# A change to a kernel

A Trainium2 kernel in raw Bass. Each change is traced through the code before it is run; then its result is given, and at the end why.

## The inputs

From the reference program:

~~~python
kernel_name = 'mk_recurrent_d1_jaxref_r4_1ab953'
_drawn_inputs = setup_inputs
def setup_inputs(seed: int=0):
    np.random.seed(seed)
    _w = jnp.asarray
    def _L0_attn_setup():
        import jax, jax.numpy as jnp
        import numpy as np
        D_MODEL = 256
        NUM_HEADS = 16
        HEAD_DIM = D_MODEL // NUM_HEADS
        SCALE = float(np.sqrt(HEAD_DIM))
        def _xavier(key, shape):
            fan_out, fan_in = shape
            lim = float(np.sqrt(6.0 / (fan_in + fan_out)))
            return jax.random.uniform(key, shape, jnp.float32, -lim, lim)
        key = jax.random.key(seed)
        kx, kqkv, ko = jax.random.split(key, 3)
        B, T = (2, 512)
        x = jax.random.normal(kx, (B, T, D_MODEL), jnp.float32)
        W_qkv = _xavier(kqkv, (3 * D_MODEL, D_MODEL))
        b_qkv = jnp.zeros((3 * D_MODEL,), jnp.float32)
        W_o = _xavier(ko, (D_MODEL, D_MODEL))
        b_o = jnp.zeros((D_MODEL,), jnp.float32)
        return {'x': x, 'W_qkv': W_qkv, 'b_qkv': b_qkv, 'W_o': W_o, 'b_o': b_o}
    _L0_attn_in = _L0_attn_setup()
    def _L0_ffn_setup():
        import jax, jax.numpy as jnp
        import numpy as np
        E = 16
        K = 4
        NG = 4
        TG = 2
        SCALE = 2.5
        NORM_TOPK = True
        H = 256
        I = 128
        SH_I = I * 2
        B, S = (2, 512)
        key = jax.random.key(seed)
        ks = jax.random.split(key, 9)
        def w(k, shape, fan_in):
            return jax.random.normal(k, shape, jnp.float32) * (1.0 / np.sqrt(fan_in))
        return {'hidden_states': jax.random.normal(ks[0], (B, S, H), jnp.float32), 'gate_w': w(ks[1], (E, H), H), 'gate_bias': jnp.zeros((E,), jnp.float32), 'Wg': w(ks[2], (E, I, H), H), 'Wu': w(ks[3], (E, I, H), H), 'Wd': w(ks[4], (E, H, I), I), 'Ws_g': w(ks[5], (SH_I, H), H), 'Ws_u': w(ks[6], (SH_I, H), H), 'Ws_d': w(ks[7], (H, SH_I), SH_I)}
    _L0_ffn_in = _L0_ffn_setup()
    _d = {'L0_attn_x': _L0_attn_in['x'], 'L0_attn_W_qkv': _L0_attn_in['W_qkv'], 'L0_attn_b_qkv': _L0_attn_in['b_qkv'], 'L0_attn_W_o': _L0_attn_in['W_o'], 'L0_attn_b_o': _L0_attn_in['b_o'], 'L0_ffn_gate_w': _L0_ffn_in['gate_w'], 'L0_ffn_gate_bias': _L0_ffn_in['gate_bias'], 'L0_ffn_Wg': _L0_ffn_in['Wg'], 'L0_ffn_Wu': _L0_ffn_in['Wu'], 'L0_ffn_Wd': _L0_ffn_in['Wd'], 'L0_ffn_Ws_g': _L0_ffn_in['Ws_g'], 'L0_ffn_Ws_u': _L0_ffn_in['Ws_u'], 'L0_ffn_Ws_d': _L0_ffn_in['Ws_d']}
    _x0 = _d['L0_attn_x']
    _d['L0_attn_x'] = jax.random.normal(jax.random.fold_in(jax.random.key(seed), 1), (4, 1024, 256), dtype=_x0.dtype)
    del _x0
    return _d
def setup_inputs(seed=0):
    import zlib
    import numpy as np
    out = dict(_drawn_inputs(seed))
    spreads = {'L0_attn_b_qkv': (0.0, 0.1), 'L0_attn_b_o': (0.0, 0.1), 'L0_ffn_gate_bias': (0.0, 0.1)}
    factors = {}
    for name, (base, spread) in spreads.items():
        noise = np.random.default_rng([zlib.crc32(name.encode()), seed]).standard_normal(out[name].shape)
        drawn = base * np.exp(spread * noise) if base else spread * noise
        out[name] = jnp.asarray(drawn.astype(out[name].dtype))
    for name, factor in factors.items():
        out[name] = (out[name] * factor).astype(out[name].dtype)
    return out
~~~

## The kernel

This version passes the check below. Parts that the changes do not touch are left out, as marked.

~~~python
from contextlib import ExitStack
import concourse.bass as bass
from concourse import mybir
F32 = mybir.dt.float32
F32R = mybir.dt.float32r
BF16 = mybir.dt.bfloat16
ALU = mybir.AluOpType
ACT = mybir.ActivationFunctionType
AX = mybir.AxisListType
P = 128
NB, T, D = 4, 1024, 256
HEADS, HD = 16, 16
N = NB * T
TILES = N // P
TB = T // P
KC = D // P
E, TOPK, NG, TG = 16, 4, 4, 2
EPG = E // NG
I = 128
NE = E + 2
CH = 512
CT = CH // P
CPB = T // CH
HPG = 4
GROUPS = NB * HEADS // HPG
GPB = HEADS // HPG
VW = HD + 1
KT = T // P
PARTS = 3
STACK = 6 * HD
ROWS = STACK + PARTS
EPS = 1e-5
ROUTE_SCALE = 2.5
PRODUCTS = [(0, 0), (1, 0), (2, 0), (0, 1), (1, 1), (0, 2)]
def ds(start, size):
    return bass.ds(start, size)
class Link:
    def __init__(self, eng, sem, start=0):
        self.eng, self.sem, self.start, self.n = eng, sem, start, 0
    def put(self, ins):
        ins.then_inc(self.sem, 1)
        self.n += 1
    def wait(self):
        self.eng.wait_ge(self.sem, self.start + self.n)
    def __call__(self, ins):
        self.put(ins)
        self.wait()
def project_and_ffn(nc, t, scr, xg, ident):
    with ExitStack() as ctx:
        sb = lambda name, shape, dt=F32: ctx.enter_context(nc.sbuf_tensor(name, shape, dt))
        sem = lambda name: ctx.enter_context(nc.semaphore(name))
        wqk32 = sb("wqk32", [P, KC, 2 * D])
        wqk = [sb(f"wqk{i}", [P, KC, 2 * D], F32R) for i in range(2)]
        wvg = sb("wvg_sb", [P, KC, D + E])
        bqk = sb("bqk_sb", [P, 4])
# ... lines 56 to 60 left out
        xTb = sb("xTb", [P, KC, T])
        xT = [sb(f"xT{i}", [P, KC, N], F32R) for i in range(2)]
        qk32 = sb("qk32", [P, 2, CH])
        rest = sb("rest", [P, 2, CH])
        parts = sb("parts", [P, 2, PARTS, CH], BF16)
        vst = sb("vst", [P, GPB, KT, HPG, VW])
        logit = sb("logit", [P, TILES, E])
        score = sb("score", [P, TILES, E])
        sfc = sb("sfc", [P, TILES, E])
        beats = sb("beats", [P, TILES, E])
        rank = sb("rank", [P, TILES, E])
        cw = sb("cw", [P, NE, TILES])
        top = sb("top", [P, 7, TILES, NG])
        wsum = sb("wsum", [P, TILES])
        WG, WU, WD = 0, KC * I, 2 * KC * I
        we32 = sb("we32", [P, 2, 2 * KC * I + D])
        we = [sb(f"we{i}", [P, 2, 2 * KC * I + D], F32R) for i in range(2)]
        sg = sb("sg", [P, 2, CH])
        act32 = sb("act32", [P, 2, CH])
        act = [sb(f"act{i}", [P, 2, CH], F32R) for i in range(2)]
        gu = ctx.enter_context(nc.psum_tensor("gu", [P, 4, 512], F32))
        yy = ctx.enter_context(nc.psum_tensor("yy", [P, 4, 512], F32))
        PASSES = [(0, 0), (1, 0), (0, 1)]
        x_first, x_rest, w_in = sem("x_first"), sem("x_rest"), sem("w_in")
        ident_zero, ident_ready = sem("ident_zero"), sem("ident_ready")
        dve_link = sem("dve_link")
        wqk_high, wqk_ready = sem("wqk_high"), sem("wqk_ready")
# ... lines 88 to 91 left out
        xT_high, xT_ready = sem("xT_high"), sem("xT_ready")
        v_ready, v_copied = sem("v_ready"), sem("v_copied")
        v_stored = sem("v_stored")
        qk_ready, qk_copied = sem("qk_ready"), sem("qk_copied")
        rest_ready, mid_ready, split_done = sem("rest_ready"), sem("mid_ready"), sem("split_done")
        parts_stored = [sem(f"parts_stored{i}") for i in range(2)]
        sig_ready, cw_ready = sem("sig_ready"), sem("cw_ready")
        we_in = [sem(f"we_in{i}") for i in range(2)]
        we_high = sem("we_high")
        we_ready = sem("we_ready")
        g_ready, u_ready = sem("g_ready"), sem("u_ready")
        silu_done, act_done = sem("silu_done"), sem("act_done")
        act_high, act_low = sem("act_high"), sem("act_low")
        y_ready, y_added = sem("y_ready"), sem("y_added")
        block = ctx.enter_context(nc.Block())
# ... lines 107 to 113 stand in the diff
            sp.dma_start(xg[:, 0:TB, :], xv[:, 0:TB, :]).then_inc(x_first, 16)
            sp.dma_start(wvg[:], t["wvg"]).then_inc(w_in, 16)
            sp.dma_start(bqk[:], t["bqk"]).then_inc(w_in, 16)
# ... lines 117 to 152 stand in the diff
            pool.wait_ge(ident_zero, 1)
            nc.gpsimd.affine_select(out=ident[:], in_=ident[:], compare_op=ALU.not_equal, fill=1.0, base=0,
                                    pattern=[[-1, P]], channel_multiplier=1).then_inc(ident_ready, 1)
            pool.sem_inc(xT_ready, 2)
# ... lines 157 to 187 stand in the diff
                for half in range(CPB):
                    a.wait_ge(t_done, 2 * b + half + 2)
# ... lines 190 to 242 stand in the diff
            LN_LINKS = 12
            def layernorm(b):
                link = Link(v, dve_link, b * LN_LINKS)
                for k in range(TB):
                    ins = nc.vector.bn_stats(stats[:, k, :], xg[:, b * TB + k, :])
                link(ins)
                even, odd = stats[:, :, 0:3], stats[:, :, 3:6]
                link.put(nc.vector.tensor_tensor(ln[:, 0], even[:, :, 1], odd[:, :, 1], ALU.add))
                link.put(nc.vector.tensor_tensor(ln[:, 1], even[:, :, 1], odd[:, :, 1], ALU.subtract))
                link(nc.vector.tensor_tensor(ln[:, 2], even[:, :, 2], odd[:, :, 2], ALU.add))
                link.put(nc.vector.scalar_tensor_tensor(ln[:, 5], ln[:, 1], 0.25, ln[:, 1], ALU.mult, ALU.mult))
                link.put(nc.vector.tensor_scalar(ln[:, 6], ln[:, 2], 1.0 / D, EPS, ALU.mult, ALU.add))
                link(nc.vector.tensor_scalar(ln[:, 0], ln[:, 0], 0.5, None, ALU.mult))
                nc.vector.tensor_tensor(ln[:, 4], ln[:, 5], ln[:, 6], ALU.add).then_inc(var_ready, 1)
                v.wait_ge(std_ready, b + 1)
                link(nc.vector.reciprocal(ln[:, 5], ln[:, 3]))
                link(nc.vector.tensor_tensor(ln[:, 6], ln[:, 5], ln[:, 5], ALU.mult))
                link(nc.vector.tensor_tensor(ln[:, 6], ln[:, 6], ln[:, 4], ALU.mult))
                link(nc.vector.tensor_scalar(ln[:, 6], ln[:, 6], -0.5, 1.5, ALU.mult, ALU.add))
                link(nc.vector.tensor_tensor(ln[:, 7], ln[:, 5], ln[:, 6], ALU.mult))
                for k in range(TB):
                    row = xg[:, ds(b * TB + k, 1), :].rearrange("p a d -> p (a d)")
                    ins = nc.vector.tensor_scalar(row, row, ln[:, 0, k:k + 1], ln[:, 7, k:k + 1],
                                                  ALU.subtract, ALU.mult)
# ... lines 267 to 274 stand in the diff
                s4 = sfc[:].rearrange("p t (g e) -> p t g e", e=EPG)
                link.put(nc.vector.tensor_tensor(top[:, 0], s4[:, :, :, 0], s4[:, :, :, 1], ALU.max))
                link.put(nc.vector.tensor_tensor(top[:, 1], s4[:, :, :, 0], s4[:, :, :, 1], ALU.min))
                link.put(nc.vector.tensor_tensor(top[:, 2], s4[:, :, :, 2], s4[:, :, :, 3], ALU.max))
                link(nc.vector.tensor_tensor(top[:, 3], s4[:, :, :, 2], s4[:, :, :, 3], ALU.min))
                link.put(nc.vector.tensor_tensor(top[:, 4], top[:, 0], top[:, 2], ALU.max))
                link.put(nc.vector.tensor_tensor(top[:, 5], top[:, 0], top[:, 2], ALU.min))
                link(nc.vector.tensor_tensor(top[:, 6], top[:, 1], top[:, 3], ALU.max))
# ... lines 283 to 298 stand in the diff
                link.wait()
                link(nc.vector.tensor_scalar(top[:, 4], top[:, 3], -1.0, 3.0e38, ALU.add, ALU.mult))
                b3 = top[:, 3].unsqueeze(3).broadcast_to([P, TILES, NG, EPG])
                b4 = top[:, 4].unsqueeze(3).broadcast_to([P, TILES, NG, EPG])
# ... lines 303 to 309 stand in the diff
                link.wait()
                link(nc.vector.tensor_tensor(rank[:], beats[:], score[:], ALU.mult))
                link(nc.vector.tensor_reduce(wsum[:], rank[:], AX.X, ALU.add))
# ... lines 313 to 379 stand in the diff
                    turned = yy if half == 0 else gu
                    for k in range(CT):
                        for c in range(KC):
# ... lines 383 to 439 stand in the diff
        sem = lambda name: ctx.enter_context(nc.semaphore(name))
        ident16 = sb("ident16", [P, P], BF16)
        qs = sb("qs", [P, 3, HPG, T], BF16)
        ks = sb("ks", [P, 3, HPG, T], BF16)
# ... lines 444 to 453 left out
        sp_ = ctx.enter_context(nc.psum_tensor("s_rows", [P, 2, T], F32))
        xp = ctx.enter_context(nc.psum_tensor("s_cols", [P, 2, CH], F32))
        pv = ctx.enter_context(nc.psum_tensor("pv", [P, CH], F32))
        mp = ctx.enter_context(nc.psum_tensor("turned", [P, CH], F32))
        ident16_ready = sem("ident16_ready")
        const_ready = sem("const_ready")
        stack_in = [sem(f"stack_in{u}") for u in range(3)]
# ... lines 461 to 464 left out
        turned, turned_read = sem("turned_ready"), sem("turned_read")
# ... lines 466 to 469 left out
        dve_link = sem("dve_link2")
        block = ctx.enter_context(nc.Block())
        STEPS = 2 * KT
        UNITS = HPG * TB
        SHARE = [3, 2, 3, 2, 3, 2, 3, 2, 3, 2, 3, 2, 2, 0, 0, 0]
# ... lines 475 to 480 stand in the diff
            return [0, 1, 3, 4][hd]
        def turn_of_out(qh):
            return [2, 5][qh]
        LOOPS = (GROUPS - 1) // 3
        assert LOOPS * 3 == GROUPS - 1
        @block.sync
        def _(sp):
# ... lines 488 to 497 stand in the diff
                load(u, u)
            sp.dma_start(xin[:], t["x"].rearrange("(t p) d -> p t d", p=P)).then_inc(x_in, 16)
            with sp.Fori(0, LOOPS - 1) as it:
                for u in range(3):
                    sp.wait_ge(pv_done, STEPS * (3 * it + u + 1) + 2)
                    load(3 * it + u + 3, u)
            sp.wait_ge(pv_done, STEPS * (GROUPS - 3) + 2)
            load(GROUPS - 1, 0)
            sp.wait_ge(x_in, 16)
        @block.gpsimd
        def _(pool):
            nc.gpsimd.memset(ks[STACK:ROWS].rearrange("r u j t -> r (u j t)"), -1.0).then_inc(const_ready, 1)
            pool.wait_ge(const_ready, 3)
            pool.sem_inc(mx_split, 2)
            def split(G, hd):
                i, head = hd % 2, G * HPG + hd
                pool.wait_ge(row_max, G * UNITS + (hd + 1) * TB + 2)
                if isinstance(G, int) and G == 0:
                    if hd >= 2:
                        pool.wait_ge(turned, hd - 1)
                elif hd >= 2:
                    pool.wait_ge(turned, PROLOGUE_TURNS + TURNS * (G - 1) + turn_of_rows(hd - 2) + 1)
                else:
                    pool.wait_ge(turned, PROLOGUE_TURNS + TURNS * (G - 1))
# ... lines 522 to 533 left out
        def _(a):
            a.sem_inc(exp_done, 2)
            a.sem_inc(pv_copied, 1)
            def rows(G, u, hd, use):
                a.wait_ge(turned, use + 1)
                if not (isinstance(G, int) and G == 0 and hd == 0):
                    a.wait_ge(rows_in, 16 * (G * HPG + hd))
# ... lines 541 to 545 left out
            def copy_pv(G, qh):
                r = 2 * G + qh
                a.wait_ge(pv_done, (r + 1) * KT + 2)
                nc.scalar.copy(oT[:, qh], pv[:]).then_inc(pv_copied, 1)
# ... lines 550 to 610 left out
        def _(pe):
            pe.sem_inc(pv_done, 2)
            pe.wait_ge(const_ready, 3)
            pe.wait_ge(ident16_ready, 1)
            def unit(G, u, n):
                hd, k = n // TB, n % TB
                pe.wait_ge(row_max, G * UNITS + n + 1)
                for kh in range(T // CH):
                    ins = nc.tensor.matmul(sp_[:, n % 2, kh * CH:(kh + 1) * CH],
                                           qs[0:STACK, u, hd, k * P:(k + 1) * P],
                                           ks[0:STACK, u, hd, kh * CH:(kh + 1) * CH], start=True, stop=True)
                ins.then_inc(s_ready, 1)
            def turn_rows(G, hd, use):
                pe.wait_ge(mx_split, G * HPG + hd + 1 + 2)
                pe.wait_ge(turned_read, use + 1)
                nc.tensor.transpose(mp[0:PARTS * TB, 0:P // 2].bitcast(BF16),
                                    mparts[:, hd % 2].rearrange("p s k -> p (s k)"), ident16[:])\
                    .then_inc(turned, 1)
            def turn_out(G, qh, use):
                pe.wait_ge(pv_copied, 2 * G + qh + 2)
                pe.wait_ge(turned_read, use + 1)
                for k in range(CT):
                    ins = nc.tensor.transpose(mp[:, k * P:(k + 1) * P], oT[:, qh, k * P:(k + 1) * P], ident[:])
                ins.then_inc(turned, 1)
            def scores(G, u, s, j):
                qh, k = s // KT, s % KT
                pe.wait_ge(exp_done, G * (STEPS * HPG) + s * HPG + j + 1)
                ins = nc.tensor.matmul(xp[:, j % 2], ks[0:ROWS, u, j, k * P:(k + 1) * P],
                                       qs[0:ROWS, u, j, qh * CH:(qh + 1) * CH], start=True, stop=True)
                ins.then_inc(x_ready, 1)
                return ins
            def values(G, u, s):
                qh, k = s // KT, s % KT
                pe.wait_ge(exp_done, G * (STEPS * HPG) + s * HPG + HPG + 2)
                if k == 0:
                    pe.wait_ge(pv_copied, 2 * G + qh + 1)
                for j in range(HPG):
                    ins = nc.tensor.matmul(pv[32 * j:32 * j + VW, :], vg[:, u, k, j, :],
                                           prob[:, (s % 2) * HPG + j], start=(k == 0), stop=(k == KT - 1))
                ins.then_inc(pv_done, 1)
            def group(G, u, it, ahead):
                use = PROLOGUE_TURNS + TURNS * G
                pe.wait_ge(rows_in, 16 * HPG * (G + 1))
# ... lines 654 to 660 stand in the diff
                    scores(G, u, s, 1)
                    for k in range(3):
                        if k == 1:
                            if s % KT:
# ... lines 665 to 671 left out
                    if s % KT == KT - 1:
                        values(G, u, s)
                    if s == OUT_AT:
                        turn_out(G, 0, use + (turn_of_out(0) if ahead else 0))
# ... lines 676 to 682 stand in the diff
                if hd:
                    turn_rows(0, hd - 1, hd - 1)
            turn_rows(0, HPG - 1, HPG - 1)
            with pe.Fori(0, LOOPS) as it:
# ... lines 687 to 689 left out
def project_out(nc, t, xg, o_all, xin, ident):
    with ExitStack() as ctx:
        sb = lambda name, shape, dt=F32: ctx.enter_context(nc.sbuf_tensor(name, shape, dt))
        sem = lambda name: ctx.enter_context(nc.semaphore(name))
# ... lines 694 to 699 left out
        tp = ctx.enter_context(nc.psum_tensor("tp", [P, 2, KC, CH], F32))
        spj = ctx.enter_context(nc.psum_tensor("spj", [P, 2, CT, D], F32))
        w_in = sem("wo_in")
# ... lines 703 to 709 left out
        CHUNKS = N // CH
        @block.sync
        def _(sp):
            sp.dma_start(wo[:], t["wo"]).then_inc(w_in, 16)
            sp.dma_start(bo[:], t["bo"].to_broadcast([P, D])).then_inc(w_in, 16)
            for c in range(CHUNKS):
                sp.wait_ge(res_ready, c + 1)
                sp.dma_start(ov[c], res[:, c % 2]).then_inc(stored[c % 2], 16)
            for s in stored:
                sp.wait_ge(s, 16 * CHUNKS // 2)
        @block.gpsimd
        def _(pool):
            for c in range(CHUNKS):
                pool.wait_ge(s_biased, c + 1)
                pool.wait_ge(gate_ready, c + 1)
                nc.gpsimd.tensor_tensor(res[:, c % 2], res[:, c % 2], gate[:, c % 2], ALU.mult).then_inc(gated, 1)
        @block.scalar
        def _(a):
# ... lines 728 to 736 left out
            for c in range(CHUNKS):
# ... lines 738 to 743 left out
                nc.scalar.copy(oT[:, c % 2, 0], tp[:, c % 2, 0]).then_inc(oT_act, 1)
# ... lines 745 to 747 left out
        def _(v):
            v.wait_ge(w_in, 32)
# ... lines 750 to 768 left out
        def _(pe):
            def turn(c):
# ... lines 771 to 774 left out
                for k in range(CT):
                    for h in range(KC):
                        ins = nc.tensor.transpose(tp[:, c % 2, h, k * P:(k + 1) * P],
                                                  heads[:, c % 2, k, h * P:(h + 1) * P], ident[:])
                ins.then_inc(t_done, 1)
            pe.wait_ge(w_in, 32)
            turn(0)
            for c in range(CHUNKS):
# ... lines 783 to 788 left out
                for k in range(CT):
                    for h in range(KC):
                        ins = nc.tensor.matmul(spj[:, c % 2, k], oT[:, c % 2, h, k * P:(k + 1) * P], wo[:, h, :],
                                               start=(h == 0), stop=(h == KC - 1))
                ins.then_inc(s_ready, 1)
def build(nc, t):
    with ExitStack() as ctx:
# ... lines 796 to 802 stand in the diff
        o_all = ctx.enter_context(nc.sbuf_tensor("o_all", [P, GROUPS, TB, HPG * HD], F32))
        xin = ctx.enter_context(nc.sbuf_tensor("xin", [P, TILES, D], F32))
        x_in = ctx.enter_context(nc.semaphore("x_in"))
        attention(nc, t, scr, o_all, xin, ident, x_in)
        project_out(nc, t, xg, o_all, xin, ident)
def kernel(**inputs):
    import numpy as np
    import concourse.bacc as bacc
    from concourse.bass_utils import run_bass_kernel_spmd
    a = {k[3:]: np.asarray(v) for k, v in inputs.items()}
# ... lines 813 to 821 stand in the diff
        "wvg": by_contraction(np.concatenate([a["attn_W_qkv"][2 * D:], a["ffn_gate_w"]])),
        "bqk": np.ascontiguousarray(a["attn_b_qkv"][0:2 * D].reshape(4, P).T),
        "bv": a["attn_b_qkv"][2 * D:].reshape(1, D),
# ... lines 825 to 835 left out
~~~

## The check

Each version is built for the chip and then run in the instruction-level simulator with its race detector on. The run must end, and the outputs must be finite and agree with the reference within bounds. A version can fail by a data race, a semaphore race, a deadlock, NaN or inf, wrong values, a read of memory that it has not written, or a refusal by the build. The simulator fills memory that was never written with NaN and refuses most reads of bytes that still belong to an earlier tile. The race detector takes semaphore waits and drains, with what follows from them, as order. Queue order serves between TensorE's matmuls and transposes, except in the row-tile case below; on another engine it does not order a compute instruction's write after an earlier compute instruction's read, whatever the distance. It also counts as data races, when nothing orders them, two engines on one PSUM bank and 32-partition quadrant, reads included; two matmuls from different row tiles of one tiling mode into one bank and quadrant; and two Pool instructions in which different Q7 cores both read or both write the same 16 partitions, the cores being counted from each operand's start partition. A wait on an engine's compute instruction covers its earlier compute instructions. Most reads of SBUF or PSUM bytes last written under another tensor's name are refused, padding included.

## Change 1, to the kernel above

~~~diff
--- before.py
+++ after.py
@@ -107,7 +107,13 @@
         CHUNKS = N // CH
         PAIRS = NE // 2
         PAIR_STEPS = 2 * CHUNKS
+        STEPS = PAIRS * PAIR_STEPS
         SPLIT_AT = 2
+        QK_AT = {4 * m + 1: m for m in range(4)}
+        def v_bank(k):
+            return (yy, gu)[k % 4 // 2][:, 2 + k % 2]
+        def tile_of(c):
+            return (c % NB * CPB + c // NB) * CT
         @block.sync
         def _(sp):
             xv = t["x"].rearrange("(t p) d -> p t d", p=P)
@@ -117,36 +123,45 @@
             sp.dma_start(bv[:], t["bv"].to_broadcast([P, D])).then_inc(w_in, 16)
             sp.dma_start(gbias[:], t["gbias"].to_broadcast([P, E])).then_inc(w_in, 16)
             for b in range(1, NB):
+                if b > 1:
+                    sp.wait_ge(x_rest, 16 * (b - 1))
                 sp.dma_start(xg[:, b * TB:(b + 1) * TB, :], xv[:, b * TB:(b + 1) * TB, :]).then_inc(x_rest, 16)
-            sp.dma_start(wqk32[:], t["wqk"]).then_inc(w_in, 16)
-            for i in range(2):
-                sp.dma_start(we32[:, i], t["we"][i]).then_inc(we_in[i], 16)
+                if b == 1:
+                    sp.dma_start(wqk32[:], t["wqk"]).then_inc(w_in, 16)
+                    for i in range(2):
+                        sp.dma_start(we32[:, i], t["we"][i]).then_inc(we_in[i], 16)
             sp.sem_inc(v_stored, 16)
             for s in parts_stored:
                 sp.sem_inc(s, 32)
             with sp.Fori(0, NB) as b:
-                sp.wait_ge(v_copied, TB * b + TB + 2)
+                sp.wait_ge(v_copied, TB * b + TB + 4)
                 sp.dma_start(scr["v"][ds(b * GPB, GPB)].rearrange("g p n -> p g n"),
                              vst[:].rearrange("p g k j w -> p g (k j w)")).then_inc(v_stored, 16)
-            with sp.Fori(0, NB) as b:
-                for n in range(2 * 4):
-                    half, m = n // 4, n % 4
-                    sp.wait_ge(split_done, 8 * b + n + 1)
-                    for i in range(2):
-                        group = GPB * b + (m % 2) * 2 + i
-                        sp.dma_start(
-                            scr["qk"][ds(group, 1), m // 2].rearrange("a s r t -> r (a s) t")[
-                                :, :, half * CH:(half + 1) * CH],
-                            parts[64 * i:64 * i + 64, n % 2],
-                        ).then_inc(parts_stored[n % 2], 16)
-            with sp.Fori(1, PAIRS) as pair:
+            def load_expert(pair, i):
+                sp.wait_ge(we_ready, 2 * pair + i + 1)
+                sp.dma_start(we32[:, i], t["we"][ds(2 * pair + i, 1)].rearrange("a p n -> p (a n)"))\
+                    .then_inc(we_in[i], 16)
+            def store_parts(pair, m):
+                sp.wait_ge(split_done, 4 * (pair - 1) + m + 1)
                 for i in range(2):
-                    sp.wait_ge(we_ready, 2 * pair + i + 1)
-                    sp.dma_start(we32[:, i], t["we"][ds(2 * pair + i, 1)].rearrange("a p n -> p (a n)"))\
-                        .then_inc(we_in[i], 16)
+                    sp.dma_start(
+                        scr["qk"][ds(GPB * (pair - 1) + (m % 2) * 2 + i, 1), m // 2].rearrange(
+                            "a s r t -> r (a s) t"),
+                        parts[64 * i:64 * i + 64, m % 2],
+                    ).then_inc(parts_stored[m % 2], 16)
+            load_expert(1, 0)
+            load_expert(1, 1)
+            with sp.Fori(1, PAIRS - 1) as pair:
+                load_expert(pair + 1, 0)
+                store_parts(pair, 0)
+                load_expert(pair + 1, 1)
+                for m in range(1, 4):
+                    store_parts(pair, m)
+            for m in range(4):
+                store_parts(PAIRS - 1, m)
             sp.wait_ge(v_stored, 16 + 16 * NB)
             for s in parts_stored:
-                sp.wait_ge(s, 32 + 4 * 32 * NB)
+                sp.wait_ge(s, 32 + 2 * 32 * CHUNKS)
         @block.gpsimd
         def _(pool):
             nc.gpsimd.memset(ident[:], 0.0).then_inc(ident_zero, 1)
@@ -157,31 +172,41 @@
             with pool.Fori(0, NB) as b:
                 for half in range(CPB):
                     pool.wait_ge(xT_high, 2 * b + half + 1)
-                    cols = ds(b * T + half * CH, CH)
+                    cols = ds((half * NB + b) * CH, CH)
                     nc.gpsimd.tensor_tensor(xT[1][:, :, cols], xTb[:, :, half * CH:(half + 1) * CH],
                                             xT[0][:, :, cols].bitcast(F32), ALU.subtract).then_inc(xT_ready, 1)
-            with pool.Fori(0, NB) as b:
-                for n in range(2 * 4):
-                    k = 8 * b + n
-                    pool.wait_ge(qk_copied, k + 1 + 4)
-                    nc.gpsimd.tensor_tensor(rest[:, n % 2], qk32[:, n % 2], parts[:, n % 2, 0], ALU.subtract)\
-                        .then_inc(rest_ready, 1)
-                    pool.wait_ge(mid_ready, k + 1)
-                    nc.gpsimd.tensor_tensor(parts[:, n % 2, 2], rest[:, n % 2], parts[:, n % 2, 1], ALU.subtract)\
-                        .then_inc(split_done, 1)
-            with pool.Fori(0, PAIRS) as pair:
+            def ffn_pair(pair, first=False):
                 for q in range(PAIR_STEPS):
-                    pool.wait_ge(act_high, pair * PAIR_STEPS + q + 1)
-                    nc.gpsimd.tensor_tensor(act[1][:, q % 2], act32[:, q % 2], act[0][:, q % 2].bitcast(F32),
-                                            ALU.subtract).then_inc(act_low, 1)
+                    n = pair * PAIR_STEPS + q
+                    if not (first and q == 0):
+                        pool.wait_ge(act_high, n)
+                        h = (q - 1) % 2
+                        nc.gpsimd.tensor_tensor(act[1][:, h], act32[:, h], act[0][:, h].bitcast(F32),
+                                                ALU.subtract).then_inc(act_low, 1)
+                    if not first and q - 1 in QK_AT:
+                        m = QK_AT[q - 1]
+                        pool.wait_ge(qk_copied, 4 * (pair - 1) + m + 1 + 2)
+                        nc.gpsimd.tensor_tensor(rest[:, m % 2], qk32[:, m % 2], parts[:, m % 2, 0], ALU.subtract)\
+                            .then_inc(rest_ready, 1)
+                    if not first and q - 2 in QK_AT:
+                        m = QK_AT[q - 2]
+                        pool.wait_ge(mid_ready, 4 * (pair - 1) + m + 1)
+                        nc.gpsimd.tensor_tensor(parts[:, m % 2, 2], rest[:, m % 2], parts[:, m % 2, 1],
+                                                ALU.subtract).then_inc(split_done, 1)
+            ffn_pair(0, first=True)
+            with pool.Fori(1, PAIRS) as pair:
+                ffn_pair(pair)
+            pool.wait_ge(act_high, STEPS)
+            nc.gpsimd.tensor_tensor(act[1][:, 1], act32[:, 1], act[0][:, 1].bitcast(F32), ALU.subtract)\
+                .then_inc(act_low, 1)
         @block.scalar
         def _(a):
-            a.sem_inc(qk_copied, 4)
-            a.sem_inc(silu_done, 2)
-            with a.Fori(0, NB) as b:
+            a.sem_inc(qk_copied, 2)
+            a.sem_inc(silu_done, 1)
+            def std(b):
                 a.wait_ge(var_ready, b + 1)
                 nc.scalar.activation(ln[:, 3], ln[:, 4], ACT.Sqrt).then_inc(std_ready, 1)
-            with a.Fori(0, NB) as b:
+            def turned_x(b, last):
                 a.wait_ge(xn_ready, b + 1)
                 a.wait_ge(t_done, 2 * b + 1)
                 nc.scalar.copy(xnb[:], xg[:, ds(b * TB, TB), :]).then_inc(xnb_ready, 1)
@@ -190,53 +215,60 @@
                     a.wait_ge(xT_ready, 2 * b + half + 1)
                     turned = yy[:, 0:KC, :] if half == 0 else gu[:, 0:KC, :]
                     nc.scalar.copy(xTb[:, :, half * CH:(half + 1) * CH], turned).then_inc(xTb_ready, 1)
-                    nc.scalar.copy(xT[0][:, :, ds(b * T + half * CH, CH)], turned).then_inc(xT_high, 1)
-            a.wait_ge(w_in, 80)
-            nc.scalar.copy(wqk[0][:], wqk32[:]).then_inc(wqk_high, 1)
-            a.wait_ge(v_copied, TILES + 2)
-            nc.scalar.activation(score[:], logit[:], ACT.Sigmoid).then_inc(sig_ready, 1)
-            with a.Fori(0, NB) as b:
-                for n in range(2 * 4 + 1):
-                    k = 8 * b + n
-                    if n < 8:
-                        a.wait_ge(qk_ready, k + 1)
-                        a.wait_ge(parts_stored[n % 2], 32 * (4 * b + n // 2 + 1))
-                        nc.scalar.activation(qk32[:, n % 2], gu[:, n % 4], ACT.Identity,
-                                             bias=bqk[:, n % 4:n % 4 + 1])
-                        nc.scalar.activation(parts[:, n % 2, 0], gu[:, n % 4], ACT.Identity,
-                                             bias=bqk[:, n % 4:n % 4 + 1]).then_inc(qk_copied, 1)
-                    if n > 0:
-                        a.wait_ge(rest_ready, k)
-                        nc.scalar.copy(parts[:, (n - 1) % 2, 1], rest[:, (n - 1) % 2]).then_inc(mid_ready, 1)
+                    nc.scalar.copy(xT[0][:, :, ds((half * NB + b) * CH, CH)], turned).then_inc(xT_high, 1)
+                    if half == 0 and not last:
+                        std(b + 1)
+            std(0)
+            with a.Fori(0, NB - 1) as b:
+                turned_x(b, False)
+            turned_x(NB - 1, True)
             def high_weights(pair, i):
                 a.wait_ge(we_in[i], 16 * (pair + 1))
                 if not (isinstance(pair, int) and pair == 0 and i == 0):
                     a.wait_ge(y_ready, (2 * pair + i - 1) * CHUNKS + 2)
                 nc.scalar.copy(we[0][:, i], we32[:, i]).then_inc(we_high, 1)
-            def ffn_pair(pair, last):
-                for q in range(PAIR_STEPS + 1):
+            high_weights(0, 0)
+            a.wait_ge(w_in, 80)
+            nc.scalar.copy(wqk[0][:], wqk32[:]).then_inc(wqk_high, 1)
+            a.wait_ge(v_copied, TILES + 4)
+            nc.scalar.activation(score[:], logit[:], ACT.Sigmoid).then_inc(sig_ready, 1)
+            def ffn_pair(pair, first=False, last=False):
+                for q in range(PAIR_STEPS):
                     n = pair * PAIR_STEPS + q
                     if q == SPLIT_AT:
                         high_weights(pair, 1)
                     if q == CHUNKS + SPLIT_AT and not last:
                         high_weights(pair + 1, 0)
-                    if q > 0:
+                    if not (first and q == 0):
                         a.wait_ge(act_done, n + 2)
                         a.wait_ge(y_ready, n)
                         nc.scalar.copy(act[0][:, (q - 1) % 2], act32[:, (q - 1) % 2]).then_inc(act_high, 1)
-                    if q < PAIR_STEPS:
-                        a.wait_ge(g_ready, n + 1)
-                        a.wait_ge(act_done, n + 1)
-                        nc.scalar.activation(sg[:, q % 2], gu[:, q % 2], ACT.Silu).then_inc(silu_done, 1)
-            high_weights(0, 0)
-            with a.Fori(0, PAIRS - 1) as pair:
-                ffn_pair(pair, False)
-            ffn_pair(PAIRS - 1, True)
+                    if not first and q - 1 in QK_AT:
+                        m = QK_AT[q - 1]
+                        a.wait_ge(qk_ready, 4 * (pair - 1) + m + 1)
+                        a.wait_ge(parts_stored[m % 2], 32 * (2 * (pair - 1) + m // 2 + 1))
+                        nc.scalar.activation(qk32[:, m % 2], gu[:, 2 + m % 2], ACT.Identity, bias=bqk[:, m:m + 1])
+                        nc.scalar.activation(parts[:, m % 2, 0], gu[:, 2 + m % 2], ACT.Identity,
+                                             bias=bqk[:, m:m + 1]).then_inc(qk_copied, 1)
+                    if not first and q - 2 in QK_AT:
+                        m = QK_AT[q - 2]
+                        a.wait_ge(rest_ready, 4 * (pair - 1) + m + 1)
+                        nc.scalar.copy(parts[:, m % 2, 1], rest[:, m % 2]).then_inc(mid_ready, 1)
+                    a.wait_ge(g_ready, n + 1)
+                    a.wait_ge(act_done, n + 1)
+                    nc.scalar.activation(sg[:, q % 2], gu[:, 0], ACT.Silu).then_inc(silu_done, 1)
+            ffn_pair(0, first=True)
+            with a.Fori(1, PAIRS - 1) as pair:
+                ffn_pair(pair)
+            ffn_pair(PAIRS - 1, last=True)
+            a.wait_ge(act_done, STEPS + 2)
+            a.wait_ge(y_ready, STEPS)
+            nc.scalar.copy(act[0][:, 1], act32[:, 1]).then_inc(act_high, 1)
         @block.vector
         def _(v):
             nc.vector.memset(vst[:], 1.0)
-            nc.vector.memset(cw[:, E:NE, :], 1.0)
-            v.sem_inc(v_copied, 2)
+            nc.vector.memset(cw[:, 0:2, :], 1.0).then_inc(cw_ready, 1)
+            v.sem_inc(v_copied, 4)
             v.sem_inc(act_done, 2)
             v.sem_inc(y_added, 2)
             v.sem_inc(we_ready, 2)
@@ -267,8 +299,12 @@
                 ins.then_inc(xn_ready, 1)
                 v.wait_ge(xn_ready, b + 1)
                 assert link.n == LN_LINKS, link.n
-            def route():
-                link = Link(v, dve_link, LN_LINKS * NB)
+            def add_rank(link, vals, cmp, count, width, d):
+                n = width - d
+                link(nc.vector.tensor_tensor(cmp[:, :, 0:n], vals[:, :, 0:n], vals[:, :, d:width], ALU.is_ge))
+                link(nc.vector.tensor_tensor(count[:, :, d:width], count[:, :, d:width], cmp[:, :, 0:n], ALU.add))
+                link(nc.vector.tensor_tensor(count[:, :, 0:n], count[:, :, 0:n], cmp[:, :, 0:n], ALU.subtract))
+            def route_groups(link):
                 v.wait_ge(sig_ready, 1)
                 link(nc.vector.tensor_tensor(sfc[:], score[:], gbias[:].unsqueeze(1).broadcast_to([P, TILES, E]),
                                              ALU.add))
@@ -283,16 +319,8 @@
                 link(nc.vector.tensor_tensor(top[:, 5], top[:, 5], top[:, 6], ALU.max))
                 link.put(nc.vector.memset(top[:, 1], 0.0))
                 link(nc.vector.tensor_tensor(top[:, 0], top[:, 4], top[:, 5], ALU.add))
-                def add_ranks(vals, cmp, count, width):
-                    for d in range(1, width):
-                        n = width - d
-                        link(nc.vector.tensor_tensor(cmp[:, :, 0:n], vals[:, :, 0:n], vals[:, :, d:width],
-                                                     ALU.is_ge))
-                        link(nc.vector.tensor_tensor(count[:, :, d:width], count[:, :, d:width],
-                                                     cmp[:, :, 0:n], ALU.add))
-                        link(nc.vector.tensor_tensor(count[:, :, 0:n], count[:, :, 0:n], cmp[:, :, 0:n],
-                                                     ALU.subtract))
-                add_ranks(top[:, 0], top[:, 2], top[:, 1], NG)
+                for d in range(1, NG):
+                    add_rank(link, top[:, 0], top[:, 2], top[:, 1], NG, d)
                 for g in range(NG):
                     link.put(nc.vector.tensor_scalar(top[:, 3, :, g:g + 1], top[:, 1, :, g:g + 1],
                                                      float(TG - (NG - 1 - g)), None, ALU.is_lt))
@@ -303,7 +331,7 @@
                 link(nc.vector.tensor_tensor(s4, s4, b3, ALU.mult))
                 link.put(nc.vector.memset(rank[:], 0.0))
                 link(nc.vector.tensor_tensor(s4, s4, b4, ALU.add))
-                add_ranks(sfc[:], beats[:], rank[:], E)
+            def route_weights(link):
                 for e in range(E):
                     link.put(nc.vector.tensor_scalar(beats[:, :, e:e + 1], rank[:, :, e:e + 1],
                                                      float(TOPK - (E - 1 - e)), None, ALU.is_lt))
@@ -313,67 +341,78 @@
                 link(nc.vector.tensor_scalar(wsum[:], wsum[:], 1e-20, None, ALU.add))
                 link(nc.vector.reciprocal(wsum[:], wsum[:]))
                 link(nc.vector.tensor_scalar(wsum[:], wsum[:], ROUTE_SCALE, None, ALU.mult))
-                nc.vector.tensor_tensor(cw[:, 0:E, :].rearrange("p e t -> p t e"), rank[:],
+                nc.vector.tensor_tensor(cw[:, 2:NE, :].rearrange("p e t -> p t e"), rank[:],
                                         wsum[:].unsqueeze(2).broadcast_to([P, TILES, E]), ALU.mult)\
                     .then_inc(cw_ready, 1)
-            v.wait_ge(x_first, 16)
-            layernorm(0)
-            v.wait_ge(x_rest, 16 * (NB - 1))
-            with v.Fori(1, NB) as b:
-                layernorm(b)
-            v.wait_ge(w_in, 80)
-            with v.Fori(0, NB) as b:
+            def value(b):
                 v.wait_ge(v_stored, 16 * b + 16)
                 for k in range(TB):
+                    bank = v_bank(k)
                     v.wait_ge(v_ready, TB * b + k + 1)
                     nc.vector.tensor_tensor(
                         vst[:, :, k, :, 0:HD],
-                        yy[:, 2 + k % 2, 0:D].rearrange("p (g j d) -> p g j d", g=GPB, j=HPG),
+                        bank[:, 0:D].rearrange("p (g j d) -> p g j d", g=GPB, j=HPG),
                         bv[:].rearrange("p (g j d) -> p g j d", g=GPB, j=HPG), ALU.add)
                     nc.vector.tensor_copy(logit[:, ds(b * TB + k, 1), :].rearrange("p a e -> p (a e)"),
-                                          yy[:, 2 + k % 2, D:D + E]).then_inc(v_copied, 1)
-            v.wait_ge(wqk_high, 1)
-            nc.vector.tensor_tensor(wqk[1][:], wqk32[:], wqk[0][:].bitcast(F32), ALU.subtract)\
-                .then_inc(wqk_ready, 1)
-            route()
+                                          bank[:, D:D + E]).then_inc(v_copied, 1)
+            v.wait_ge(x_first, 16)
+            layernorm(0)
+            with v.Fori(0, NB - 1) as b:
+                v.wait_ge(x_rest, 16 * b + 16)
+                layernorm(b + 1)
+                v.wait_ge(w_in, 80)
+                value(b)
+            value(NB - 1)
             def low_weights(pair, i):
                 v.wait_ge(we_high, 2 * pair + i + 1)
                 nc.vector.tensor_tensor(we[1][:, i], we32[:, i], we[0][:, i].bitcast(F32), ALU.subtract)\
                     .then_inc(we_ready, 1)
-            def ffn_pair(pair, last):
-                for q in range(PAIR_STEPS + 1):
+            def add_y(pair, q):
+                n = pair * PAIR_STEPS + q
+                v.wait_ge(y_ready, n + 2)
+                v.wait_ge(y_added, n - 1 + 2)
+                c, h = (q - 1) % CHUNKS, (q - 1) % 2
+                for k in range(CT):
+                    tile = tile_of(c) + k
+                    ins = nc.vector.scalar_tensor_tensor(
+                        xg[:, tile, :], yy[:, 2 * h + k // 2, (k % 2) * D:(k % 2 + 1) * D],
+                        cw[:, ds(2 * pair + (q - 1) // CHUNKS, 1), tile], xg[:, tile, :], ALU.mult, ALU.add)
+                ins.then_inc(y_added, 1)
+            def ffn_pair(pair, link=None, last=False):
+                for q in range(PAIR_STEPS):
                     n = pair * PAIR_STEPS + q
                     if q == SPLIT_AT:
                         low_weights(pair, 1)
                     if q == CHUNKS + SPLIT_AT and not last:
                         low_weights(pair + 1, 0)
-                    if q < PAIR_STEPS:
-                        v.wait_ge(silu_done, n + 1 + 2)
-                        v.wait_ge(u_ready, n + 1)
-                        v.wait_ge(y_ready, n + 1)
-                        nc.vector.tensor_tensor(act32[:, q % 2], sg[:, q % 2], gu[:, 2 + q % 2], ALU.mult)\
-                            .then_inc(act_done, 1)
-                    if q > 0:
-                        v.wait_ge(cw_ready, 1)
-                        v.wait_ge(y_ready, n + 2)
-                        v.wait_ge(y_added, n - 1 + 2)
-                        c, i, h = (q - 1) % CHUNKS, (q - 1) // CHUNKS, (q - 1) % 2
-                        for k in range(CT):
-                            tile = c * CT + k
-                            ins = nc.vector.scalar_tensor_tensor(
-                                xg[:, tile, :], yy[:, 2 * h + k // 2, (k % 2) * D:(k % 2 + 1) * D],
-                                cw[:, ds(2 * pair + i, 1), tile], xg[:, tile, :], ALU.mult, ALU.add)
-                        ins.then_inc(y_added, 1)
+                    v.wait_ge(silu_done, n + 1 + 1)
+                    v.wait_ge(u_ready, n + 1)
+                    v.wait_ge(y_ready, n + 1)
+                    nc.vector.tensor_tensor(act32[:, q % 2], sg[:, q % 2], gu[:, 1], ALU.mult)\
+                        .then_inc(act_done, 1)
+                    if not (link and q == 0):
+                        add_y(pair, q)
+                    if link and q > 0:
+                        add_rank(link, sfc[:], beats[:], rank[:], E, q)
             low_weights(0, 0)
-            with v.Fori(0, PAIRS - 1) as pair:
-                ffn_pair(pair, False)
-            ffn_pair(PAIRS - 1, True)
+            v.wait_ge(wqk_high, 1)
+            nc.vector.tensor_tensor(wqk[1][:], wqk32[:], wqk[0][:].bitcast(F32), ALU.subtract)\
+                .then_inc(wqk_ready, 1)
+            link = Link(v, dve_link, LN_LINKS * NB)
+            route_groups(link)
+            v.wait_ge(cw_ready, 1)
+            ffn_pair(0, link)
+            route_weights(link)
+            v.wait_ge(cw_ready, 2)
+            with v.Fori(1, PAIRS - 1) as pair:
+                ffn_pair(pair)
+            ffn_pair(PAIRS - 1, last=True)
+            add_y(PAIRS, 0)
         @block.tensor
         def _(pe):
             pe.sem_inc(t_done, 1)
             pe.sem_inc(y_ready, 2)
             pe.wait_ge(ident_ready, 1)
-            pe.wait_ge(w_in, 80)
             with pe.Fori(0, NB) as b:
                 pe.wait_ge(xnb_ready, b + 1)
                 for half in range(CPB):
@@ -383,57 +422,59 @@
                             ins = nc.tensor.transpose(turned[:, c, k * P:(k + 1) * P],
                                                       xnb[:, half * CT + k, c * P:(c + 1) * P], ident[:])
                     ins.then_inc(t_done, 1)
+                pe.wait_ge(w_in, 80)
                 for k in range(TB):
                     if k % CT == 0:
                         pe.wait_ge(xTb_ready, 2 * b + k // CT + 1)
                     pe.wait_ge(v_copied, TB * b + k + 1)
                     for c in range(KC):
-                        ins = nc.tensor.matmul(yy[:, 2 + k % 2, 0:D + E], xTb[:, c, k * P:(k + 1) * P],
+                        ins = nc.tensor.matmul(v_bank(k)[:, 0:D + E], xTb[:, c, k * P:(k + 1) * P],
                                                wvg[:, c, :], start=(c == 0), stop=(c == KC - 1))
                     ins.then_inc(v_ready, 1)
                 pe.wait_ge(xT_high, 2 * b + 2)
+            pe.wait_ge(v_copied, TILES + 4)
             pe.wait_ge(xT_ready, 2 * NB + 2)
-            pe.wait_ge(wqk_ready, 1)
-            def three_pass(out, weights, w_cols, c_rhs):
+            def three_pass(out, weights, rhs):
                 n = 0
                 for c in range(KC):
                     for wp, xp in PASSES:
-                        ins = nc.tensor.matmul(out, weights(wp, c), c_rhs(xp, c), start=(n == 0),
+                        ins = nc.tensor.matmul(out, weights(wp, c), rhs(xp, c), start=(n == 0),
                                                stop=(n == KC * len(PASSES) - 1))
                         n += 1
                 return ins
-            with pe.Fori(0, NB) as b:
-                for n in range(2 * 4):
-                    half, m = n // 4, n % 4
-                    pe.wait_ge(qk_copied, 8 * b + n + 1)
-                    three_pass(gu[:, n % 4], lambda wp, c: wqk[wp][:, c, m * P:(m + 1) * P], None,
-                               lambda xp, c: xT[xp][:, c, ds(b * T + half * CH, CH)]).then_inc(qk_ready, 1)
-            pe.wait_ge(qk_copied, 8 * NB + 4)
-            def ffn_pair(pair):
-                for q in range(PAIR_STEPS + 1):
+            def ffn_pair(pair, first=False):
+                for q in range(PAIR_STEPS):
                     n = pair * PAIR_STEPS + q
-                    if q % CHUNKS == 0 and q < PAIR_STEPS:
+                    if q % CHUNKS == 0:
                         pe.wait_ge(we_ready, 2 * pair + q // CHUNKS + 1 + 2)
-                    if q < PAIR_STEPS:
-                        c0, i = q % CHUNKS * CH, q // CHUNKS
-                        for at, bank, free, ready in ((WG, 0, silu_done, g_ready), (WU, 2, act_done, u_ready)):
-                            pe.wait_ge(free, n + 1)
-                            three_pass(gu[:, bank + q % 2],
-                                       lambda wp, c: we[wp][:, i, at + c * I:at + (c + 1) * I], None,
-                                       lambda xp, c: xT[xp][:, c, c0:c0 + CH]).then_inc(ready, 1)
-                    if q > 0:
-                        pe.wait_ge(act_low, n)
-                        pe.wait_ge(y_added, n)
-                        h, i = (q - 1) % 2, (q - 1) // CHUNKS
-                        for k in range(CT):
-                            for m, (wp, ap) in enumerate(PASSES):
-                                ins = nc.tensor.matmul(yy[:, 2 * h + k // 2, (k % 2) * D:(k % 2 + 1) * D],
-                                                       act[ap][:, h, k * P:(k + 1) * P], we[wp][:, i, WD:WD + D],
-                                                       start=(m == 0), stop=(m == len(PASSES) - 1))
-                        ins.then_inc(y_ready, 1)
-            with pe.Fori(0, PAIRS - 1) as pair:
+                    c0, i = q % CHUNKS * CH, q // CHUNKS
+                    for at, bank, free, count, ready in ((WG, 0, silu_done, n + 1, g_ready),
+                                                         (WU, 1, act_done, n + 2, u_ready)):
+                        pe.wait_ge(free, count)
+                        three_pass(gu[:, bank], lambda wp, c: we[wp][:, i, at + c * I:at + (c + 1) * I],
+                                   lambda xp, c: xT[xp][:, c, c0:c0 + CH]).then_inc(ready, 1)
+                    if not first and q in QK_AT:
+                        m = QK_AT[q]
+                        pe.wait_ge(qk_copied, 4 * (pair - 1) + m + 1)
+                        three_pass(gu[:, 2 + m % 2], lambda wp, c: wqk[wp][:, c, m * P:(m + 1) * P],
+                                   lambda xp, c: xT[xp][:, c, ds((pair - 1) * CH, CH)]).then_inc(qk_ready, 1)
+                    if not (first and q == 0):
+                        down(n, q)
+            def down(n, q):
+                pe.wait_ge(act_low, n)
+                pe.wait_ge(y_added, n)
+                h, i = (q - 1) % 2, (q - 1) // CHUNKS % 2
+                for k in range(CT):
+                    for m, (wp, ap) in enumerate(PASSES):
+                        ins = nc.tensor.matmul(yy[:, 2 * h + k // 2, (k % 2) * D:(k % 2 + 1) * D],
+                                               act[ap][:, h, k * P:(k + 1) * P], we[wp][:, i, WD:WD + D],
+                                               start=(m == 0), stop=(m == len(PASSES) - 1))
+                ins.then_inc(y_ready, 1)
+            ffn_pair(0, first=True)
+            pe.wait_ge(wqk_ready, 1)
+            with pe.Fori(1, PAIRS) as pair:
                 ffn_pair(pair)
-            ffn_pair(PAIRS - 1)
+            down(STEPS, 0)
 def attention(nc, t, scr, o_all, xin, ident, x_in):
     with ExitStack() as ctx:
         sb = lambda name, shape, dt=F32: ctx.enter_context(nc.sbuf_tensor(name, shape, dt))
@@ -475,6 +516,7 @@
         UNIT_AT = {0: (0, 0, 0), 2: (1, 0, 1), 3: (1, 1, 1)}
         TURN_AT = {4: 0, 8: 1, 11: 2, 14: 3}
         OUT_AT = 9
+        STACK_DMAS = 2 * len(PRODUCTS) * CPB
         TURNS = HPG + 2
         PROLOGUE_TURNS = HPG
         def turn_of_rows(hd):
@@ -488,10 +530,12 @@
             def load(G, u):
                 for i, (qp, kp) in enumerate(PRODUCTS):
                     for side, dst, part in ((0, qs, qp), (1, ks, kp)):
-                        sp.dma_start(
-                            dst[i * HD:(i + 1) * HD, u],
-                            scr["qk"][ds(G, 1), side, part].rearrange("a (j d) t -> d (a j) t", j=HPG),
-                        ).then_inc(stack_in[u], 16)
+                        for half in range(CPB):
+                            sp.dma_start(
+                                dst[i * HD:(i + 1) * HD, u, :, half * CH:(half + 1) * CH],
+                                scr["qk"][ds(half * GROUPS + G, 1), side, part].rearrange(
+                                    "a (j d) t -> d (a j) t", j=HPG),
+                            ).then_inc(stack_in[u], 16)
                 sp.dma_start(vg[:, u].rearrange("p k j w -> p (k j w)"),
                              scr["v"][ds(G, 1)].rearrange("a p n -> p (a n)")).then_inc(v_in[u], 16)
             for u in range(3):
@@ -654,7 +698,7 @@
                 pe.wait_ge(v_in[u], 16 * (it + 1))
                 un = (u + 1) % 3
                 if ahead:
-                    pe.wait_ge(stack_in[un], 16 * 12 * (it + (2 if un == 0 else 1)))
+                    pe.wait_ge(stack_in[un], STACK_DMAS * 16 * (it + (2 if un == 0 else 1)))
                 n = 0
                 for s in range(STEPS):
                     scores(G, u, s, 0)
@@ -676,7 +720,7 @@
                     if ahead and s in TURN_AT:
                         turn_rows(G + 1, TURN_AT[s], use + turn_of_rows(TURN_AT[s]))
                 turn_out(G, 1, use + (turn_of_out(1) if ahead else 1))
-            pe.wait_ge(stack_in[0], 16 * 12)
+            pe.wait_ge(stack_in[0], STACK_DMAS * 16)
             for hd in range(HPG):
                 for k in range(TB):
                     unit(0, 0, hd * TB + k)
@@ -796,7 +840,7 @@
         xg = ctx.enter_context(nc.sbuf_tensor("xg", [P, TILES, D], F32))
         ident = ctx.enter_context(nc.sbuf_tensor("ident", [P, P], F32))
         scr = {
-            "qk": nc.dram_tensor("qk_parts", [GROUPS, 2, PARTS, HPG * HD, T], BF16).ap(),
+            "qk": nc.dram_tensor("qk_parts", [CPB * GROUPS, 2, PARTS, HPG * HD, CH], BF16).ap(),
             "v": nc.dram_tensor("v_ones", [GROUPS, P, KT * HPG * VW], F32).ap(),
         }
         project_and_ffn(nc, t, scr, xg, ident)
@@ -813,9 +857,9 @@
     def by_contraction(w):
         return np.ascontiguousarray(w.T.reshape(KC, P, -1).transpose(1, 0, 2))
     def experts(w, shared):
-        w = np.concatenate([w, shared.reshape(-1, I, D)])
+        w = np.concatenate([shared.reshape(-1, I, D), w])
         return w.transpose(0, 2, 1).reshape(-1, KC, P, I).transpose(0, 2, 1, 3).reshape(-1, P, KC * I)
-    wd = np.concatenate([a["ffn_Wd"].transpose(0, 2, 1), a["ffn_Ws_d"].T.reshape(-1, I, D)])
+    wd = np.concatenate([a["ffn_Ws_d"].T.reshape(-1, I, D), a["ffn_Wd"].transpose(0, 2, 1)])
     arrays = {
         "x": a["attn_x"].reshape(N, D),
         "wqk": by_contraction(a["attn_W_qkv"][0:2 * D]),
~~~

### Trace

1. Hunks in order.
 - Constants: `STEPS = 144`, `QK_AT = {1:0, 5:1, 9:2, 13:3}`, `v_bank`, `tile_of`.
 - SP: `x_rest` loads are chained, wqk/we loads come earlier, expert loads interleave with part stores, and `v_copied`/`parts_stored` counts change.
 - Pool: xT columns become half-major, and the qk split moves into `ffn_pair`.
 - ACT: `std`/`turned_x`, qk inside the FFN, gate bank gu0 alone.
 - DVE: layernorm, `value`, routing and FFN are interleaved; shared experts take `cw[0:2]`.
 - PE: four value banks, qk inside the FFN, `down`.
 - Attention: two loads per product and side, 24 DMAs. DRAM: `qk_parts` is [32,2,3,64,512]. Host: shared experts first.

2. Input semaphores. `w_in` gets wvg, bqk, bv, gbias and wqk: 5 × 16 = 80, and wqk is issued at b=1 before any SP wait. `x_rest`: SP waits 16(b-1) before load b, so one load is in flight; DVE waits 16b+16 before `layernorm(b+1)`, which is exactly that load.

3. Value banks. k=0,1 go to yy2, yy3; k=2,3 to gu2, gu3. `v_copied` starts at 4. PE waits 8b+k+1: k=0 needs 1, and k=4 needs 5, meaning copy 0 is done, the last user of yy2. For b=3, k=7 the wait is 32, so copies 0 to 27 are done, and index 27 is the same bank as 31. Transposes use banks 0:2, so no bank is shared with ACT's copies. SP's 8b+8+4 and ACT's 32+4 are full counts.

4. Can layernorm and values deadlock? DVE runs `layernorm(b+1)` before `value(b)` and waits `std_ready` b+2. ACT gives that after half 0 of `turned_x(b)`, needing `var_ready` b+2 (DVE issues it just before waiting) and `t_done` 2b+2 from PE's first transpose set. PE does both transpose sets before any wait on `v_copied`. No cycle. At b=2 `turned_x` calls `std(3)`; the last call, b=3, skips it. `ln[:, 3]` is rewritten only after `var_ready`, behind DVE's earlier reads.

5. xTb reuse. ACT writes half h of batch b after `t_done` 2b+h+2, which PE raises after all value matmuls of b-1, and after `xT_ready` 2b+h+1, which from an initial 2 means pool item 2b+h-2, the previous user of that half. xnb is guarded by `t_done` 2b+1.

6. Start of the FFN. gu0/gu1 were read by ACT's transposed copy; `pe.wait_ge(xT_high, 2 * b + 2)` covers that. yy2/3 and gu2/3 were read by DVE; `pe.wait_ge(v_copied, TILES + 4)` covers that. `xT_ready` 10 covers both halves of xT.

7. Single banks for gate and up. `silu_done` starts at 1: n=0 needs 1, n=1 needs 2, hence silu 0 has read gu0. `act_done` starts at 2 and PE waits n+2: n=1 needs 3, hence product 0 has read gu1. DVE waits `silu_done` n+2, that is silu n itself. `sg` slot reuse: ACT's `act_done` n+1 means product n-2. All are right by one count each.

8. Activation chain. Item n-1 is rounded at step n: `act_done` n+2 means product n-1; `y_ready` n means down item n-3, the previous user of that slot. Pool waits `act_high` n; PE's `down` waits `act_low` n and `y_added` n, that is add n-3, the previous reader of its yy pair. DVE overwrites act32 after `y_ready` n+1, down item n-2. For n=16 the slot (q-1)%2 is 1 and item 15 is odd. Tail: ACT, pool and PE finish item 143 with 144; `add_y(9, 0)` waits `y_ready` 146, uses chunk 7 and cw index 18-1=17.

9. Does the step order close a loop? PE step n: g, u, perhaps qk, then down n-1. u(n) needs product n-1, from DVE step n-1. DVE's add at n-1 waits for down n-2, which PE issues at step n-1 after u(n-1), whose bank needs product n-2. Each arrow goes backward in step or to an earlier instruction of the same step.

10. The qk pieces. PE at q=1 (pair 1) waits `qk_copied` 1 of an initial 2; m=2 needs 3, copy of m=0, same bank gu2. ACT copies at q=2, pool subtracts at q=2, ACT rounds at q=3, pool finishes at q=3; the last, m=3, runs at q=14 and 15, inside 16 steps. ACT's `parts_stored` wait is 32 for m=0 and 64 for m=2, the two DMAs of m=0; it also covers pool's old reads of qk32 and `rest`. Final 32+2·32·8 = 544: 8 pairs, two pieces per parity, 32 each. A possible stall: SP waits for `load_expert(pair+1, 1)` between stores 0 and 1. That needs `low_weights(pair, 1)` at DVE q=2, which depends on ACT's `high_weights` at q=2, and through it on the expert load made one iteration earlier and on PE's down item 16·pair-1 at q=0, not on store 1. It proceeds.

11. Weights. `load_expert(1,0)` waits `we_ready` 3, initial 2 plus low(0,0). The SP loop runs pairs 1 to 7, loading 2 to 8. `high_weights(pair,1)` at q=2 needs `y_ready` 16·pair+2, down item 16·pair-1, which PE does at q=0. `down` at q=0 takes i = (-1)//8 % 2 = 1, the previous pair's weights, not yet overwritten. PE first reads wqk after `wqk_ready`.

12. Routing. `add_rank` runs at q=1..15, the 15 distances for E=16, each linked; rank's memset is covered by the next `link`. `Link` has neither `__len__` nor `__bool__`, so `if link` is true. Pair 0 reads cw 0 and 1, ones from the memset, behind `cw_ready` 1; item 15 is added at pair 1, q=0 with index 1. `cw[:, 2:NE]` is written in `route_weights` and `cw_ready` 2 precedes pair 1.

13. Chunk mapping. Chunk c = half·4+b; `tile_of(5)` = (1·2+1)·4 = 12, batch 1 second half. Group index 4c+g = half·16+4b+g matches `half * GROUPS + G`. Store shape [64,3,512] equals the parts slice; load [16,4,512] equals the qs slice. The host order of all three expert weights matches cw.

14. Attention counts. 6·2·2 = 24 DMAs per load, and both printed waits use `STACK_DMAS`. Whether an omitted line also waits on `stack_in` cannot be read here. The last value for u=0 is 6·384 = 2304; the Trainium skill does not state a semaphore maximum. One load per slot is in flight, so the full count is exact.

15. PSUM neighbours in the FFN: ACT on gu0 or gu2/3, DVE on gu1 or yy, PE on another bank or behind a wait. The skill's PSUM rule is collision per bank and quadrant; steps 3, 7, 8 and 10 keep them apart. The groups sharing a yy bank run one after another, so `first_mm` clearing only bits leaves the finished half intact, as that page says.

16. No fault is found. The riskiest new access is the single-bank up projection in gu1, closed by `(WU, 1, act_done, n + 2, u_ready)`. The forecast is that the check passes, with the unseen attention lines as the remaining doubt.

Verdict before the run: it passes the check (chance of passing: 88 in 100).

### Result

The version passed the check.

## Why change 1 passed

A near version failed with a semaphore race:

~~~text
SemaphoreRace: DVE (I-8140) waits for semaphore $101 x_rest >= 16, which can be met by SP (I-57) (incremented it to 16) and also by SP (I-59) (incremented it to 48): on hardware the wait may pass after either.
~~~

From that version to this one:

~~~diff
--- before.py
+++ after.py
@@ -124,8 +124,11 @@
             sp.dma_start(gbias[:], t["gbias"].to_broadcast([P, E])).then_inc(w_in, 16)
             for b in range(1, NB):
+                if b > 1:
+                    sp.wait_ge(x_rest, 16 * (b - 1))
                 sp.dma_start(xg[:, b * TB:(b + 1) * TB, :], xv[:, b * TB:(b + 1) * TB, :]).then_inc(x_rest, 16)
-            sp.dma_start(wqk32[:], t["wqk"]).then_inc(w_in, 16)
-            for i in range(2):
-                sp.dma_start(we32[:, i], t["we"][i]).then_inc(we_in[i], 16)
+                if b == 1:
+                    sp.dma_start(wqk32[:], t["wqk"]).then_inc(w_in, 16)
+                    for i in range(2):
+                        sp.dma_start(we32[:, i], t["we"][i]).then_inc(we_in[i], 16)
             sp.sem_inc(v_stored, 16)
             for s in parts_stored:
~~~

The easiest place to break was the new per-batch use of `x_rest`. The kernel before the change waited once, `v.wait_ge(x_rest, 16 * (NB - 1))`, that is 48, the total of all three loads, so their finishing order did not matter. The change replaces this by `v.wait_ge(x_rest, 16 * b + 16)` before `layernorm(b + 1)`, which needs 16 to mean batch 1 and 32 to mean batch 2.

The near version has that partial wait but issues the three loads back to back on one semaphore. The message says DVE's wait for 16 can be met by SP I-57 or by I-59; these are likely the first and third loads. DVE could then normalise batch 1 before its rows arrive. The rule is in the message and also in the DMA page of the Trainium skill: with two DMAs in flight on one semaphore, a later one's increments can fill the count.

The passing version adds `sp.wait_ge(x_rest, 16 * (b - 1))` for b > 1. Load 2 is issued only at 16 and load 3 only at 32, so one load is in flight and each count has one source. Moving the `wqk32` and `we32` loads to b == 1 keeps them from queueing behind those waits; that they matter for the race is not shown.

The trace in hindsight. The forecast was right. Step 2 decided it: it found the chained loads and that DVE's `16b+16` names exactly one of them. Step 16 ranked the `gu1` bank as the riskiest access, while the near run failed at `x_rest`.

Step 4 is false as worded: "before any wait on `v_copied`" holds only inside one batch. For b of 1 or more, PE's transposes follow batch b-1's waits, which reach 8b, or 8b-4 copies beyond the initial 4. Those copies belong to `value(b-1)` or earlier, which DVE issues before `layernorm(b+1)`, so no cycle follows.

Step 14 left open whether an omitted line also waits on `stack_in`, and whether 2304 is allowed. The pass shows, for the simulator only, that neither breaks the check; it does not show whether such a line exists, and the chip is not run.

To carry over. When one wait for the total of several DMAs on a shared semaphore is split into waits for partial counts, check that each later DMA is issued only after the earlier count is reached, or that each has its own semaphore.
